# A change to a kernel

A Trainium2 kernel in raw Bass. Each change is traced through the code before it is run; then its result is given, and at the end why.

## The inputs

The reference program's inputs, by name, type and shape:

~~~text
x: float32 [8, 256, 128]
cond_8: float32 [8, 8]
L0_cond_W_base: float32 [128, 128]
L0_cond_b_base: float32 [128]
L0_cond_As: float32 [8, 16, 128]
L0_cond_Bs: float32 [8, 128, 16]
L0_ffn_ln1_w: float32 [128]
L0_ffn_ln1_b: float32 [128]
L0_ffn_ln2_w: float32 [128]
L0_ffn_ln2_b: float32 [128]
L0_ffn_smha_sim: float32 [128, 8]
L0_ffn_smha_gates: float32 [8]
L0_ffn_q_proj: float32 [8, 128, 128]
L0_ffn_k_proj: float32 [8, 128, 128]
L0_ffn_v_proj: float32 [8, 128, 128]
L0_ffn_o_proj: float32 [8, 128, 128]
L0_ffn_moe_sim: float32 [128, 8]
L0_ffn_moe_gates: float32 [8]
L0_ffn_w1: float32 [8, 128, 128]
L0_ffn_w2: float32 [8, 128, 128]
L1_cond_W_up: float32 [8, 256, 128]
L1_cond_b_up: float32 [8, 256]
L1_cond_W_gate: float32 [8, 256, 128]
L1_cond_b_gate: float32 [8, 256]
L1_cond_W_down: float32 [8, 128, 256]
L1_cond_b_down: float32 [8, 128]
L1_ffn_wg: float32 [128, 16]
L1_ffn_bg: float32 [16]
L1_ffn_w1: float32 [16, 128, 32]
L1_ffn_b1: float32 [16, 32]
L1_ffn_w2: float32 [16, 32, 128]
L1_ffn_b2: float32 [16, 128]
L1_ffn_gamma: float32 [128]
L1_ffn_beta: float32 [128]
L2_cond_skill_gate: float32 [8, 128, 512]
L2_cond_skill_up: float32 [8, 128, 512]
L2_cond_skill_down: float32 [8, 512, 128]
L2_cond_shared_gate: float32 [128, 512]
L2_cond_shared_up: float32 [128, 512]
L2_cond_shared_down: float32 [512, 128]
L2_ffn_phi_w: float32 [2048, 128]
L2_ffn_phi_b: float32 [2048]
L2_ffn_expert_w: float32 [64, 128, 128]
L2_ffn_expert_b: float32 [64, 128]
L3_cond_weight: float32 [8, 128, 128]
L3_cond_mask: float32 [128, 128]
L3_cond_bias: float32 [128]
L3_ffn_Wq: float32 [128, 128]
L3_ffn_Wk_c: float32 [128, 32]
L3_ffn_Wv_c: float32 [128, 32]
L3_ffn_Wk: float32 [32, 128]
L3_ffn_Wv: float32 [32, 128]
L3_ffn_Wo: float32 [128, 128]
L3_ffn_W_shared_in: float32 [128, 512]
L3_ffn_W_shared_out: float32 [256, 128]
L3_ffn_W1_shared: float32 [128, 512]
L3_ffn_W2_experts: float32 [8, 256, 128]
L3_ffn_Wg_gate: float32 [128, 2]
L3_ffn_We_gate: float32 [128, 8]
L3_ffn_group_bias: float32 [2]
L3_ffn_expert_bias: float32 [8]
L3_ffn_norm1_w: float32 [128]
L3_ffn_norm2_w: float32 [128]
~~~

## The kernel

This version passes the check below. Parts that the changes do not touch are left out, as marked.

~~~python
import numpy as np
import concourse.bass as bass
from concourse import mybir
from contextlib import ExitStack
F32 = mybir.dt.float32
BF16 = mybir.dt.bfloat16
U32 = mybir.dt.uint32
I32 = mybir.dt.int32
ALU = mybir.AluOpType
ACT = mybir.ActivationFunctionType
X = mybir.AxisListType.X
P = 128
T = 256
K = 2
NB = 8
U = 2
NI = NB // U
E = 8
# ... lines 19 to 24 left out
DC = 32
HALF = 1024
# ... lines 27 to 32 stand in the diff
def _constants():
    cols = []
    def put(name, a):
        a = np.asarray(a, np.float32)
        full = np.zeros((P, a.shape[1]), np.float32)
        full[:a.shape[0]] = a
        at = sum(c.shape[1] for c in cols)
        CONSTS[name] = (at, at + a.shape[1], a.shape[0])
        cols.append(full)
    k = np.arange(P)
    put("ident", np.eye(P))
# ... lines 44 to 49 stand in the diff
    ang = np.arange(T, dtype=np.float32)[:, None] * inv[None]
    d = k % DH
# ... lines 52 to 58 stand in the diff
    put("selP", (np.arange(64)[:, None] % PSLOT == k[None] % PSLOT))
    put("selG", ((k[:, None] % 32 < 8) & (k[:, None] % 4 == np.arange(4 * P)[None] // P)))
# ... lines 61 to 65 left out
NBF = CONSTS["ones3"][1] - NF32
ORDER_A = {
# ... lines 68 to 74 stand in the diff
    GTR1.2 MH1.2 SPR1.2 O1.3 MOE.2 GTR0.4 NT1.3 UG0.2 SPR0.4 LOG1.3 COND.5 UG1.2 MH0.3 DN.2 MH1.3 NT0.5 QK.4
    GTR1.3 L1G.2 LOG0.5 SPR1.3 VT.4 SC.4 MOE.3 PT.4 GTR0.5 UG0.3 AT.4 SPR0.5 COND.6 O1.4 UG1.3 QK.5 DN.3 NT1.4
    SC.5 L1G.3 NT0.6 LOG1.4 VT.5 PT.5 MH0.4 GTR1.4 MH1.4 AT.5 LOG0.6 SPR1.4 O1.5 MOE.4 GTR0.6 NT1.5 UG0.4 SPR0.6
    LOG1.5 COND.7 UG1.4 MH0.5 MH1.5 DN.4 QK.6 L1G.4 GTR1.5 NT0.7 SC.6 SPR1.5 VT.6 PT.6 LOG0.7 MOE.5 AT.6 GTR0.7
# ... lines 79 to 85 stand in the diff
    QKC.4 GTR1.3 LX.2 VC.4 GX0.5 EX.4 PTC.4 GTR0.5 SI0.3 RW0.5 RW1.5 SI1.3 QKC.5 DN.3 AF1.4 AF0.6 EX.5 LX.3
    GX1.4 VC.5 PTC.5 GU0.4 GTR1.4 GU1.4 GX0.6 GTR0.6 AF1.5 SI0.4 RW0.6 RW1.6 SI1.4 GU0.5 GU1.5 GX1.5 DN.4 QKC.6
# ... lines 88 to 94 stand in the diff
    S8B0.3 GB0.4 S8B1.3 S8M0.2 GE0.4 S8M1.2 LN1.3 NH1.3 X1.2 HM0.2 GA1.3 LN0.5 S8A0.4 HM1.2 S8A1.4 NH0.5 GB1.3
    GE1.3 LA.2 L1.2 S8M0.3 GA0.5 S8M1.3 GB0.5 MXA.4 GE0.5 X1.3 S8B0.4 S8B1.4 S8A0.5 HM0.3 S8A1.5 LN0.6 LN1.4
# ... lines 97 to 208 left out
class Signals:
    def __init__(self, sem):
        self.stores_left = sem("stores_left")
# ... lines 212 to 223 stand in the diff
        self.inputs1 = sem("inputs1")
# ... lines 225 to 266 left out
        self.l1_diff = sem("l1_diff")
# ... lines 268 to 274 stand in the diff
        self.parts_stored = sem("parts_stored")
# ... lines 276 to 365 left out
def build(nc, A, out):
    with ExitStack() as ctx:
# ... lines 368 to 371 left out
        PS = [ctx.enter_context(nc.psum_tensor(f"ps{u}", [P, 4, 512], F32)) for u in range(U)]
        PF = [PS[u][:, :, :].rearrange("p b c -> p (b c)") for u in range(U)]
        cst = sb("cst", [P, NF32])
        cbf = sb("cbf", [P, NBF], BF16)
        cpart = sb("cpart", [P, 2])
        condc = sb("condc", [P, NB, E])
        def con(name):
            a, b, rows = CONSTS[name]
# ... lines 380 to 382 left out
        ident, identb = con("ident"), sb("identb", [P, P], BF16)
        ones = con("ones")
# ... lines 385 to 391 stand in the diff
                n = int(np.prod(shape[1:]))
# ... lines 393 to 404 left out
        cond = sb("cond", [P, NB, E])
        top = sb("top", [P, NB, 8])
        idx = sb("idx", [P, NB, 8], U32)
        sumb = sb("sumb", [P, NB])
        wsel = sb("wsel", [P, NB, 2])
        x2R, uR = sb("x2R", [P, NB, T]), sb("uR", [P, NB, T])
# ... lines 411 to 423 left out
        yT = per_stream("yT", [P, K, P])
# ... lines 425 to 441 stand in the diff
        def gate_pairs(shape):
# ... lines 443 to 450 stand in the diff
        lnst, lnmv, lnva, lnrs = (gate_pairs(w) for w in ([P, K, 6], [P, K, 2], [P, K], [P, K]))
        gl_, gd, gs_, gm_ = (gate_pairs([P, K, E]) for _ in range(4))
        gss, grn, glow, gtop = (gate_pairs([P, K]) for _ in range(4))
# ... lines 454 to 460 stand in the diff
        attT = [ta([P, 384]) for _ in range(U)]
        h1 = [ta([P, 2, T]) for _ in range(U)]
# ... lines 463 to 564 left out
                step(name, int(b))
# ... lines 566 to 598 stand in the diff
            def step_a(n, b):
                u = b % 2
                if n == "LE":
                    e = sp.value_load(idx[0:1, b, 0:1], min_val=0, max_val=E - 1)
                    if b >= 2:
                        sp.wait_ge(s.y1_ready, at(b - 2))
                    sp.dma_start(wexp[u], A["l1_experts"][e]).then_inc(second[u], 16)
            walk(ORDER_A["SP"], step_a)
            sp.wait_ge(s.a_done, 1)
            def step_b(n, b):
                u = b % 2
                if n == "LOAD":
                    chosen = [sp.value_load(idx[0:1, b, m:m + 1], min_val=0, max_val=E - 1) for m in range(2)]
                    if b >= 2:
                        sp.wait_ge(s.uC_mm, at(b - 2))
                    for m in range(2):
                        sp.dma_start(skw[u][:, m], A["skills"][chosen[m]]).then_inc(second[u], 16)
# ... lines 616 to 619 left out
                if n == "EBD":
                    sp.wait_ge(s.xt_added, 4 * NB)
                    sp.wait_ge(s.mcT_ready, NB)
                    sp.wait_ge(s.selp_loaded, 16)
                    for dst, n in c_loads:
                        sp.dma_start(dst, A[n]).then_inc(s.c_loaded, 16)
                    for dst, n in d_loads:
                        sp.dma_start(dst, A[n]).then_inc(s.d_loaded, 16)
            def step_d(n, b):
                u = b % 2
                if n == "ST":
                    sp.wait_ge(s.out_ready, at(b))
                    sp.dma_start(out[b], xC[u][:, :]).then_inc(out_stored[u], 16)
# ... lines 633 to 636 left out
            for u in range(2):
                sp.wait_ge(out_stored[u], 16 * NI)
            sp.sem_inc(s.stores_left, 1)
# ... lines 640 to 657 stand in the diff
                u = b % 2
                if n == "COND":
                    if b == 0:
# ... lines 661 to 670 stand in the diff
                        pe.wait_ge(s.nT_ready, nth("DVE", "NH0 NH1", f"NH{g}.{b}"))
                        for k in range(K):
# ... lines 673 to 678 stand in the diff
                        pe.wait_ge(s.sq_ready, nth("ACT", "AF0 AF1", f"AF{g}.{b}"))
# ... lines 680 to 683 left out
                    if n == f"GTR{g}":
                        pe.wait_ge(s.gate_ready, nth("DVE", "GE0 GE1", f"GE{g}.{b}"))
                        for k in range(K):
                            last = tr(bank[:, T + k * P:T + (k + 1) * P], gate4[g][u][:, k].rearrange("p c r -> p (c r)"), ident)
# ... lines 688 to 693 stand in the diff
                            pe.wait_ge(s.gelu_ready, at(b, 2, 1))
                        for h in range(2):
                            for c in range(4):
                                row = slice(32 * c, 32 * c + 32)
                                last = mm(wide[:, c, h * T:(h + 1) * T], selR[row, h, :], gateR[g][row, :], start=True, stop=True)
# ... lines 699 to 705 stand in the diff
                        for e in range(E):
                            if j == 0 and e % 4 == 0:
                                pe.wait_ge(s.scaled0, at(b, 2, e // 4))
                            last = mm(mid[:, j * T:(j + 1) * T], w0[w][:, e, :], S8a[u][:, e, :], start=e == 0, stop=e == E - 1)
                    last.then_inc(s.qk_mm, 1)
# ... lines 711 to 717 stand in the diff
                        for e in range(E):
# ... lines 719 to 785 left out
                if n == "L1G":
                    pe.wait_ge(s.y1_ready, at(b))
                    for k in range(K):
# ... lines 789 to 795 stand in the diff
                    pe.wait_ge(s.route_ready, 1)
# ... lines 797 to 949 left out
            def step_d(n, b):
                u = b % 2
                if n[:2] == "CL":
# ... lines 953 to 968 left out
                        last = mm(o, selPx[:, st_, :], mcR[:, b, :], start=False, stop=True)
# ... lines 970 to 975 stand in the diff
                    pe.wait_ge(s.C_ready, at(b, 4, q))
# ... lines 977 to 982 left out
                if n == "S":
                    pe.wait_ge(s.x3_ready, at(b))
                    mm(low[:, 0, T:2 * T], wb3[:, b, :], x2R[:, b, :], start=True, stop=True).then_inc(s.s_mm, 1)
                    if b == 0:
# ... lines 987 to 990 left out
                        last.then_inc(s.setup_mm, 1)
# ... lines 992 to 1129 left out
                step_d(n, b)
            walk(ORDER_BD["PE"], step_bd)
# ... lines 1132 to 1150 stand in the diff
                u = b % 2
                for g in range(2):
                    bank = (front, back)[g]
                    if n == f"AF{g}":
                        act.wait_ge(s.nT_T, nth("PE", "NT0 NT1", f"NT{g}.{b}"))
                        if b >= 2:
                            act.wait_ge(s.logit_mm, nth("PE", "LOG0 LOG1", f"LOG{g}.{b - 2}"))
# ... lines 1158 to 1163 left out
                        act.drain().then_inc(s.nC_ready, 1)
                        av(nsq[g][u][:, :], nrm[g][u][:, :], ACT.Square).then_inc(s.sq_ready, 1)
                    if n == f"GX{g}":
                        act.wait_ge(s.gdiff, nth("DVE", "GB0 GB1", f"GB{g}.{b}"))
                        av(gd[g][u], gd[g][u], ACT.Exp).then_inc(s.gexp, 1)
                    if n == f"GTR{g}":
                        act.wait_ge(s.gate_T, nth("PE", "GTR0 GTR1", f"GTR{g}.{b}"))
                        if b > 0:
                            act.wait_ge(s.gate_bc, nth("PE", "SPR0 SPR1", f"SPR{g}.{b - 1}"))
                        av(gateR[g], bank[:, T:2 * T], ACT.Copy).then_inc(s.gateT_ready, 1)
                for h in range(2):
                    if n == f"RW{h}":
                        act.wait_ge(s.gate_bc, nth("PE", "SPR0 SPR1", f"SPR0.{b}"))
                        if b >= 2:
                            act.wait_ge(s.attn_scaled, at(b - 2, 2, 1))
                        av(rwB[u][:, 4 * h:4 * h + 4, :].rearrange("p e t -> p (e t)"),
                           wide[:, 2 * h:2 * h + 2, :].rearrange("p c t -> p (c t)"), ACT.Copy).then_inc(s.gateB_ready, 1)
                    if n == f"GU{h}":
                        act.wait_ge(s.moe_hid, at(b, 2, h))
                        if b >= 2:
# ... lines 1184 to 1189 stand in the diff
                        act.wait_ge(s.score_mm, at(b - 2))
                    av(qkC[u].rearrange("p a t -> p (a t)"), mid, ACT.Copy).then_inc(s.qk_ready, 1)
                if n == "VC":
# ... lines 1193 to 1195 left out
                    av(vT[u].rearrange("p k d -> p (k d)"), tail[:, 0:T], ACT.Copy).then_inc(s.v_ready, 1)
# ... lines 1197 to 1201 left out
                if n == "PTC":
# ... lines 1203 to 1205 left out
                    av(attT[u], mid[:, 0:3 * P], ACT.Copy).then_inc(s.probT_ready, 1)
# ... lines 1207 to 1215 left out
                if n == "LX":
# ... lines 1217 to 1223 stand in the diff
                    act.wait_ge(s.l1_hid_mm, at(b, 2, h))
# ... lines 1225 to 1228 left out
            def step_b(n, b):
# ... lines 1230 to 1264 left out
                for h in range(2):
# ... lines 1266 to 1271 left out
                    if n == f"JN{h}":
                        act.wait_ge(s.xn_T, h + 1)
                        av(xnC[:, h * 1024:(h + 1) * 1024], PF[0][:, 1024:2048], ACT.Copy).then_inc(s.xn_copied, 1)
            low, scores = PS[0], PS[1]
            def step_d(n, b):
                u = b % 2
                if n[:2] == "CL":
# ... lines 1279 to 1284 left out
                    av(eC[u][:, 2 * a:2 * a + 2, :].rearrange("p a t -> p (a t)"), low[:, a % 2, :],
                       ACT.Exp).then_inc(s.eC_ready, 1)
                if n == "S":
# ... lines 1288 to 1290 left out
                    if b >= 2:
# ... lines 1292 to 1298 stand in the diff
                    if b >= 2:
                        act.wait_ge(s.attn_mm, NB + at(b - 2, 2, 1))
                    av(V3[u].rearrange("p t h d -> p (t h) d")[:, :, 0:DH], low[:, 1, 0:T].rearrange("p (h d) -> p h d", d=DH),
                       ACT.Copy).then_inc(s.v_ready, 1)
                if n == "NM":
                    act.wait_ge(s.nm_T, at(b))
                    av(nmT, scores[:, 0, 0:P].bitcast(BF16), ACT.Copy).then_inc(s.nmT_ready, 1)
# ... lines 1306 to 1348 left out
        def _(dve):
            V = nc.vector
            dr = dve.drain
            def rsqrt(y, v, t):
# ... lines 1353 to 1357 left out
                for _ in range(3):
# ... lines 1359 to 1361 left out
                    V.tensor_tensor(t, t, v, ALU.mult)
# ... lines 1363 to 1423 stand in the diff
                    full = [P, K, E]
                    if n == f"LN{g}":
                        src = bank[:, 0:T].rearrange("p (k d) -> p k d", k=K)
# ... lines 1427 to 1492 left out
                for h in range(2):
# ... lines 1494 to 1505 left out
                    if n == f"S8M{h}":
                        dve.wait_ge(s.gate_bc, nth("PE", "SPR0 SPR1", f"SPR1.{b}"))
                        V.tensor_tensor(S8m[u][:, half, :], S8m[u][:, half, :],
                                        wide[:, 2 * h:2 * h + 2, :].rearrange("p c (e t) -> p (c e) t", t=T),
# ... lines 1510 to 1515 stand in the diff
                    dr()
                    V.tensor_reduce(mx[u][:, 0:1], att[u][:, 0:P], X, ALU.max, negate=True)
                    V.tensor_reduce(mx[u][:, 1:2], att[u][:, P:3 * P], X, ALU.max, negate=True).then_inc(s.mx_ready, 1)
                if n == "X1":
                    dve.wait_ge(s.moe_mm, at(b))
                    V.tensor_tensor(x2R[:, b, :], tail[:, 0:T], x2R[:, b, :], ALU.add).then_inc(s.x1_ready, 1)
                for j in range(2):
                    if n == f"HM{j}":
                        dve.wait_ge(s.silu_ready, at(b, 2, j))
                        V.scalar_tensor_tensor(h1[u][:, j, :], tail[:, T:2 * T], wexp[u][:, 3 * T + 2 + j:3 * T + 3 + j],
                                               h1[u][:, j, :], ALU.add, ALU.mult).then_inc(s.hid1_ready, 1)
# ... lines 1527 to 1582 left out
            V.tensor_scalar(route, route, float(NB), None, ALU.mult)
# ... lines 1584 to 1590 stand in the diff
                V.match_replace(rR, rm8, rR, -1.0)
# ... lines 1592 to 1597 left out
            def step_b(n, b):
# ... lines 1599 to 1676 left out
                for h in range(2):
# ... lines 1678 to 1694 left out
                    if n == f"JA{h}":
                        dve.wait_ge(s.c_loaded, 16 * len(c_loads))
                        dve.wait_ge(s.yt_mm, h + 1)
                        V.tensor_tensor(ytl[:, 8 * h:8 * h + 8, :],
                                        high[:, 2 * h:2 * h + 2, :].rearrange("p c (t d) -> p (c t) d", d=P),
                                        ebb[:, 8 * h:8 * h + 8, :], ALU.add).then_inc(s.yt_ready, 1)
            low, scores = PS[0], PS[1]
            def step_d(n, b):
                u = b % 2
# ... lines 1704 to 1709 stand in the diff
                    dr()
                    V.tensor_tensor(csF[:, 0:512], csF[:, 0:512], csF[:, 512:1024], ALU.add)
                    dr()
                    V.tensor_tensor(csumS[:, :], csF[:, 0:T], csF[:, T:2 * T], ALU.add).then_inc(s.csum_ready, 1)
# ... lines 1714 to 1716 left out
                if n in ("CN0", "CN1", "CN2", "CN3"):
# ... lines 1718 to 1721 left out
                    V.tensor_tensor(some, some, rC.unsqueeze(1).to_broadcast([P, 4, T]), ALU.mult).then_inc(s.C_ready, 1)
                if n == "X3":
                    dve.wait_ge(s.Y_mm, at(b))
                    V.tensor_tensor(x3, x3, low[:, 1, 0:T], ALU.add).then_inc(s.x3_ready, 1)
# ... lines 1726 to 1817 left out
                if n == "RR":
# ... lines 1819 to 1821 left out
                    V.tensor_tensor(yF.rearrange("p k d -> p (k d)"), yF.rearrange("p k d -> p (k d)"), rsumT,
                                    ALU.add).then_inc(s.y3_ready, 1)
# ... lines 1824 to 1828 left out
                if n == "OUT":
# ... lines 1830 to 1832 left out
                    V.tensor_tensor(xC[u][:, :], x3, low[:, 3, 0:T], ALU.add).then_inc(s.out_ready, 1)
# ... lines 1834 to 1836 left out
            walk(ORDER_BD["DVE"], step_bd)
# ... lines 1838 to 1844 stand in the diff
            def step_a(n, b):
                u = b % 2
                for g in range(2):
                    if n == f"RA{g}":
                        pool.wait_ge(s.zn_stats, nth("DVE", "LN0 LN1", f"LN{g}.{b}"))
                        G.tensor_scalar(lnva[g][u], lnmv[g][u][:, :, 1], EPS, None, ALU.add)
                        pool.drain()
                        G.tensor_tensor(lnrs[g][u], lnva[g][u], half_neg, ALU.pow).then_inc(s.zn_rstd, 1)
                    if n == f"RG{g}":
# ... lines 1854 to 1860 stand in the diff
                        if j < 2:
                            G.tensor_tensor(phib, phib, phib_parts[:, j, :], ALU.subtract)
                            pool.drain()
                    pool.dma_start(phib_d.rearrange("j (p q) -> p j q", q=16), phib_parts[:, :, :]).then_inc(s.parts_stored, 16)
                if n == "PX":
                    pool.wait_ge(s.consts_bf, 1)
                    G.tensor_copy(selPx[0:64], con("selP").unsqueeze(1).to_broadcast([64, ST, P]))
                    pool.drain()
                    G.memset(mcR[64:67, :, :], 1.0)
                    pool.drain()
# ... lines 1871 to 1876 left out
            pool.drain().then_inc(s.phib_ready, 1)
# ... lines 1878 to 1880 left out
            def step_b(n, b):
                u = b % 2
                if n == "RSZ":
                    pool.wait_ge(s.zn_stats, 2 * NB + at(b))
                    G.tensor_scalar(varz[u], mv[u][:, :, 1], EPS, None, ALU.add)
                    pool.drain()
                    G.tensor_tensor(rstd[u][:, :], varz[u], half_neg, ALU.pow).then_inc(s.zn_rstd, 1)
                for h in range(2):
                    half = slice(8 * h, 8 * h + 8)
                    if n == f"JR{h}":
                        pool.wait_ge(s.xn_pre, h + 1)
                        G.tensor_scalar(var16[:, half], mv16[:, half, 1], EPS, None, ALU.add)
                        pool.drain()
                        G.tensor_tensor(rstd16[:, half], var16[:, half], neg16, ALU.pow).then_inc(s.yr_ready, 1)
# ... lines 1895 to 1900 stand in the diff
                    w = w3raw[:, b:b + 1, :].to_broadcast(batches)
                    G.tensor_tensor(wb3[:, :, :] if b == 0 else w3y[:, :, :], w, y, ALU.mult)
                if n == "WA" and b > 0:
                    pool.drain()
                    G.tensor_tensor(wb3[:, :, :], wb3[:, :, :], w3y[:, :, :], ALU.add)
                if n == "VZ":
# ... lines 1907 to 1910 left out
                    pool.drain()
                    for c in range(2):
                        G.memset(V3[c][:, :, :, DH:DH + 1], 1.0)
                    pool.drain().then_inc(s.wb3_ready, 1)
            def step_d(n, b):
                u = b % 2
                if n == "CSA":
# ... lines 1918 to 1920 left out
                    G.tensor_tensor(csA, eC[u][:, 0:4, :].rearrange("p a t -> p (a t)"),
                                    eC[u][:, 4:8, :].rearrange("p a t -> p (a t)"), ALU.add).then_inc(s.cs_pool, 1)
                if n == "CSB":
                    pool.wait_ge(s.eC_ready, at(b, 8, 5))
# ... lines 1925 to 1930 stand in the diff
                    G.tensor_tensor(qm[u], qR.unsqueeze(1).to_broadcast([P, 4, T]),
                                    con("headg").unsqueeze(2).to_broadcast([P, 4, T]), ALU.mult).then_inc(s.qm_ready, 1)
                if n == "RS1":
                    pool.wait_ge(s.ss1_ready, at(b))
                    G.tensor_scalar(msq, ss, 1.0 / P, RMS_EPS, ALU.mult, ALU.add)
                    pool.drain()
                    G.tensor_tensor(rs1, msq, half_neg, ALU.pow).then_inc(s.rs1_ready, 1)
                if n == "RS2":
                    pool.wait_ge(s.ss2_ready, at(b))
                    G.tensor_scalar(msq2, ss2, 1.0 / P, RMS_EPS, ALU.mult, ALU.add)
                    pool.drain()
# ... lines 1942 to 1948 left out
def kernel(**kw):
# ... lines 1950 to 1953 left out
    rows = lambda a: np.ascontiguousarray(np.broadcast_to(a.reshape(1, -1), (P, a.size)))
    mid = lambda a: np.ascontiguousarray(a.transpose(1, 0, 2))
    l1, l2, l3 = "L1_ffn_", "L2_cond_", "L3_ffn_"
# ... lines 1957 to 1976 left out
    A_np = {
        "x": v["x"].transpose(0, 2, 1),
# ... lines 1979 to 1991 stand in the diff
        "l1b1": v[l1 + "b1"].reshape(4, P).T, "l1b2": pairs,
# ... lines 1993 to 2008 left out
    A = {n: nc.dram_tensor("in_" + n, a.shape, F32, kind="ExternalInput").ap() for n, a in A_np.items()}
# ... lines 2010 to 2013 left out
~~~

## The check

Each version is built for the chip and then run in the instruction-level simulator with its race detector on. The run must end, and the outputs must be finite and agree with the reference within bounds. A version can fail by a data race, a semaphore race, a deadlock, NaN or inf, wrong values, a read of memory that it has not written, or a refusal by the build. The simulator fills memory that was never written with NaN and refuses most reads of bytes that still belong to an earlier tile.

## Change 1, to the kernel above

~~~diff
--- before.py
+++ after.py
@@ -27,6 +27,7 @@
 NSLOT = 64
 PSLOT = 32
 ST = 16
+HEADW = 4 * P + NB + 4 + 4 * 8 + 2 * 16
 SCALE0 = float(1.0 / np.sqrt(np.float32(P)))
 SCALE3 = float(1.0 / np.sqrt(np.float32(DH)))
 CONSTS = {}
@@ -44,6 +45,7 @@
     put("ones", np.ones((P, P)))
     put("causal", np.concatenate([np.where(k[None] <= k[:, None], 0, NEG), np.zeros((P, P)),
                                   np.where(k[None] <= k[:, None], 0, NEG)], 1))
+    put("selR", (k[:, None] % 32 == 2 * (k[:, None] // 32) + np.arange(2 * P)[None] // P))
     put("samep", (k[:, None] % PSLOT == k[None] % PSLOT))
     pair = np.arange(0, DH, 2, dtype=np.float32) / np.float32(DH)
     inv = (np.float32(1.0) / np.float32(10000.0) ** pair).astype(np.float32)
@@ -52,7 +54,6 @@
     put("cos", np.cos(ang)[:, d // 2].T)
     put("sin", np.sin(ang)[:, d // 2].T * np.where(d % 2 == 0, -1, 1)[:, None])
     put("headg", (k[:, None] % 32 // DH == np.arange(4)[None]))
-    put("selR", (k[:, None] % 32 == 2 * (k[:, None] // 32) + np.arange(2 * P)[None] // P))
     c8 = np.arange(8 * P)[None]
     put("selM", (k[:, None] % 32 == 16 * (c8 // (4 * P)) + 4 * (c8 % (4 * P) // P) + c8 % P // 32))
     put("selD", (np.arange(64)[:, None] % 32 == np.arange(HALF)[None] // PSLOT))
@@ -68,7 +69,7 @@
     "SP": """
     LE.0 LE.1 LE.2 LE.3 LE.4 LE.5 LE.6 LE.7""",
     "PE": """
-    COND.0 NT0.0 LOG0.0 GTR0.0 COND.1 SPR0.0 NT0.1 QK.0 LOG0.1 SC.0 VT.0 PT.0 GTR0.1 AT.0 SPR0.1 COND.2 O1.0
+    COND.0 WM.0 NT0.0 LOG0.0 GTR0.0 COND.1 SPR0.0 NT0.1 QK.0 LOG0.1 SC.0 VT.0 PT.0 GTR0.1 AT.0 SPR0.1 COND.2 O1.0
     QK.1 VT.1 NT1.0 SC.1 NT0.2 LOG1.0 LOG0.2 PT.1 MH0.0 AT.1 MH1.0 GTR1.0 SPR1.0 O1.1 MOE.0 GTR0.2 NT1.1 UG0.0
     COND.3 SPR0.2 LOG1.1 UG1.0 MH0.1 NT0.3 MH1.1 DN.0 QK.2 LOG0.3 GTR1.1 L1G.0 SC.2 SPR1.1 VT.2 PT.2 GTR0.3 AT.2
     MOE.1 SPR0.3 O1.2 UG0.1 QK.3 UG1.1 NT1.2 COND.4 SC.3 DN.1 LOG1.2 L1G.1 MH0.2 NT0.4 VT.3 PT.3 LOG0.4 AT.3
@@ -79,7 +80,7 @@
     UG0.5 SPR0.7 O1.6 UG1.5 QK.7 DN.5 NT1.6 SC.7 L1G.5 LOG1.6 VT.7 PT.7 MH0.6 AT.7 MH1.6 GTR1.6 SPR1.6 O1.7
     MOE.6 NT1.7 UG0.6 LOG1.7 MH0.7 UG1.6 MH1.7 GTR1.7 DN.6 SPR1.7 L1G.6 MOE.7 UG0.7 UG1.7 DN.7 L1G.7""",
     "ACT": """
-    AF0.0 GX0.0 GTR0.0 RW0.0 RW1.0 AF0.1 QKC.0 EX.0 GX0.1 VC.0 PTC.0 GTR0.1 RW0.1 RW1.1 QKC.1 VC.1 AF1.0 AF0.2
+    AF0.0 GX0.0 RX.0 GTR0.0 RW0.0 RW1.0 AF0.1 CV.0 QKC.0 EX.0 GX0.1 VC.0 PTC.0 GTR0.1 RW0.1 RW1.1 QKC.1 VC.1 AF1.0 AF0.2
     EX.1 PTC.1 GX1.0 GU0.0 GU1.0 GTR1.0 GX0.2 GTR0.2 AF1.1 SI0.0 RW0.2 RW1.2 SI1.0 GU0.1 AF0.3 GX1.1 GU1.1 DN.0
     QKC.2 GTR1.1 LX.0 GX0.3 EX.2 VC.2 PTC.2 GTR0.3 RW0.3 RW1.3 SI0.1 QKC.3 SI1.1 AF1.2 DN.1 EX.3 LX.1 AF0.4
     GX1.2 GU0.2 VC.3 PTC.3 GTR1.2 GU1.2 GX0.4 GTR0.4 AF1.3 SI0.2 RW0.4 RW1.4 SI1.2 GU0.3 DN.2 GU1.3 GX1.3 AF0.5
@@ -88,7 +89,7 @@
     GTR1.5 AF0.7 LX.4 EX.6 VC.6 PTC.6 GX0.7 GTR0.7 SI0.5 RW0.7 RW1.7 SI1.5 QKC.7 DN.5 AF1.6 EX.7 LX.5 GX1.6 VC.7
     PTC.7 GU0.6 GU1.6 GTR1.6 AF1.7 SI0.6 GU0.7 GX1.7 SI1.6 GTR1.7 GU1.7 DN.6 LX.6 SI0.7 SI1.7 DN.7 LX.7""",
     "DVE": """
-    LN0.0 NH0.0 GA0.0 GB0.0 GE0.0 LN0.1 S8A0.0 NH0.1 S8A1.0 GA0.1 MXA.0 GB0.1 GE0.1 S8B0.0 S8B1.0 S8A0.1 LN0.2
+    LN0.0 WB.0 NH0.0 WF.0 GA0.0 GB0.0 RCA.0 GE0.0 LN0.1 RCB.0 S8A0.0 NH0.1 S8A1.0 GA0.1 MXA.0 GB0.1 GE0.1 S8B0.0 S8B1.0 S8A0.1 LN0.2
     S8A1.1 NH0.2 LN1.0 NH1.0 MXA.1 GA1.0 GB1.0 GA0.2 GE1.0 S8B0.1 GB0.2 S8B1.1 S8M0.0 GE0.2 S8M1.0 LN1.1 NH1.1
     X1.0 LN0.3 HM0.0 GA1.1 S8A0.2 NH0.3 S8A1.2 HM1.0 GB1.1 GE1.1 GA0.3 LA.0 GB0.3 MXA.2 S8M0.1 GE0.3 S8M1.1 L1.0
     S8B0.2 S8B1.2 X1.1 S8A0.3 S8A1.3 LN1.2 HM0.1 NH1.2 HM1.1 LN0.4 MXA.3 GA1.2 NH0.4 LA.1 GB1.2 L1.1 GE1.2 GA0.4
@@ -212,12 +213,13 @@
         self.setup_loaded = sem("setup_loaded")
         self.w0_loaded = sem("w0_loaded")
         self.consts_loaded = sem("consts_loaded")
+        self.spread_loaded = sem("spread_loaded")
+        self.qk_loaded = sem("qk_loaded")
         self.cond_diff = sem("cond_diff")
         self.consts_bf = sem("consts_bf")
         self.setup_ready = sem("setup_ready")
         self.setup_mm = sem("setup_mm")
         self.weff_ready = sem("weff_ready")
-        self.sim_ready = sem("sim_ready")
         self.sig_exp = sem("sig_exp")
         self.route_cond_ready = sem("route_cond_ready")
         self.inputs0 = sem("inputs0")
@@ -268,7 +270,6 @@
         self.l1_exp = sem("l1_exp")
         self.route_ready = sem("route_ready")
         self.route_T = sem("route_T")
-        self.route_copied = sem("route_copied")
         self.mask_ready = sem("mask_ready")
         self.b_loaded = sem("b_loaded")
         self.phib_ready = sem("phib_ready")
@@ -385,7 +386,6 @@
         cos, sin = con("cos"), con("sin")
         arena_words = 35382
         arena = sb("arena", [P, arena_words])
-        cbf_f32 = arena[:, arena_words - NBF:arena_words]
         def region(first=0):
             at = [first]
             def take(shape, dt=F32):
@@ -425,17 +425,21 @@
         sqC = per_stream("sqC", [P, T])
         ta = region(NB * P + 2 * HALF + 8 * P + 4 + 2 * P + 2 + 12 * P)
         w0 = {n: ta([P, E, P]) for n in ("q", "k", "v", "o", "w1", "w2")}
-        ascat, bscat, wbaseT = ta([P, P]), ta([P, P]), ta([P, P])
-        bbase = ta([P, P])
-        w16 = ta([P, NB])
+        head = ta([P, HEADW])
+        head_at = [0]
+        def in_head(n):
+            head_at[0] += n
+            return head[:, head_at[0] - n:head_at[0]]
+        ascat, bscat, wbaseT, bbase = (in_head(P) for _ in range(4))
+        w16, lnp = in_head(NB), in_head(4)
+        sims = [in_head(E) for _ in range(2)]
+        gsig = [in_head(E) for _ in range(2)]
+        wg1, bg1 = in_head(16), in_head(16)
+        assert head_at[0] == HEADW
         bsw = ta([P, NB, P])
         weff = ta([P, NB, P])
-        lnp = ta([P, 4])
-        sims = [ta([P, E]) for _ in range(2)]
         simsq = ta([P, 2, E])
         simn, simt = ta([P, 2 * E]), ta([P, 2 * E])
-        gsig = [ta([P, E]) for _ in range(2)]
-        wg1, bg1 = ta([P, 16]), ta([P, 16])
         EXPW = 3 * T + 5
         wexp = [ta([P, EXPW]) for _ in range(U)]
         hsT = [yT[0][:, :, :], yT[1][:, :, :], ta([P, K, P])]
@@ -443,8 +447,8 @@
             return [[ta(shape) for _ in range(U)] for _ in range(2)]
         nhT = [nT, [xC[u][:, :].rearrange("p (k d) -> p k d", k=K) for u in range(U)]]
         nrm, nsq = [nC, x1C], [sqC, y1C]
-        gate_words = bsw.rearrange("p b o -> p (b o)")
-        gate4 = [[bsw[:, 4 * g + 2 * u:4 * g + 2 * u + 2, :].rearrange("p k (c r) -> p k c r", c=4) for u in range(U)]
+        gate_words = ta([P, NB * P])
+        gate4 = [[gate_words[:, (2 * g + u) * T:(2 * g + u + 1) * T].rearrange("p (k c r) -> p k c r", k=K, c=4) for u in range(U)]
                  for g in range(2)]
         gateR = [ta([P, T]) for _ in range(2)]
         selR = con("selR").rearrange("k (h p) -> k h p", h=2)
@@ -454,7 +458,9 @@
         l1s, l1d, l1m, l1t = ta([P, K, 16]), ta([P, K, 16]), ta([P, K, 8]), ta([P, K])
         rwB = [ta([P, E, T]) for _ in range(U)]
         S8a = [ta([P, E, T]) for _ in range(U)]
-        S8m = [ta([P, E, T]) for _ in range(U)]
+        both8m = ta([P, U * E * T])
+        S8m = [both8m[:, u * E * T:(u + 1) * E * T].rearrange("p (e t) -> p e t", e=E) for u in range(U)]
+        cbf_f32 = both8m[:, 0:NBF]
         qkC = [ta([P, 2, T]) for _ in range(U)]
         vT = [ta([P, K, P]) for _ in range(U)]
         att = [ta([P, 384]) for _ in range(U)]
@@ -566,33 +572,32 @@
         def nth(engine, steps, word):
             words = ORDER_A[engine].split()
             return sum(w.split(".")[0] in steps.split() for w in words[:words.index(word) + 1])
-        setup_loads = []
-        def arriving(dst, name):
-            setup_loads.append((dst, A[name]))
         w0_loads = [(w0[n], "L0_" + k) for n, k in (("q", "q_proj"), ("k", "k_proj"), ("v", "v_proj"), ("o", "o_proj"),
                                                     ("w1", "w1"), ("w2", "w2"))]
-        arriving(cst[:, :], "consts_f")
-        for dst, n in ((ascat, "As"), (bscat, "Bs"), (wbaseT, "W_baseT"), (bbase, "b_base"), (w16, "cond16"),
-                       (lnp, "ln"), (sims[0], "smha_sim"), (sims[1], "moe_sim"), (gsig[0], "smha_gates"),
-                       (gsig[1], "moe_gates"), (wg1, "wg1"), (bg1, "bg1"), (cond[:, :, :], "cond_bc"),
-                       (condc[:, :, :], "cond_bc")):
-            arriving(dst, n)
+        FIRST = CONSTS["causal"][0]
+        SPREAD = CONSTS["samep"][0]
         b_loads = [(l1w1, "l1w1"), (l1w2, "l1w2"), (l1b1, "l1b1"), (l1b2, "l1b2"), (l1g, "l1g"), (shw, "shared"),
                    (phiC, "phiC"), (phib, "phib"), (w3raw[:, :, :], "w3"), (mask3[:, :], "mask3")]
         c_loads = [(ebb, "expert_b")]
         d_loads = [(b3c, "bias3"), (wq, "Wq"), (wqs, "Wqs"), (wk, "Wk"),
                    (wks, "Wks"), (wkcT, "Wk_cT"), (wvcT, "Wv_cT"), (wv, "Wv"), (wo3, "Wo"), (wsi, "W_si"), (w1s, "W1_s"),
                    (wso, "W_so"), (w2e, "W2_e"), (wge, "Wge"), (bge, "bge"), (n1w, "n1w"), (n2w, "n2w")]
+        all_b = 16 * (len(b_loads) + 1)
         block = ctx.enter_context(nc.Block())
         @block.sync
         def _(sp):
-            for dst, src in setup_loads:
-                sp.dma_start(dst, src).then_inc(s.setup_loaded, 16)
-            sp.dma_start(x2R[:, 0, :], A["x"][0]).then_inc(s.inputs0, 16)
-            for b in range(1, NB):
-                sp.dma_start(x2R[:, b, :], A["x"][b]).then_inc(s.inputs1, 16)
-            for dst, src in w0_loads:
+            sp.dma_start(head, A["head"]).then_inc(s.setup_loaded, 16)
+            sp.dma_start(cst[:, 0:FIRST], A["consts_f"][:, 0:FIRST]).then_inc(s.setup_loaded, 16)
+            for dst, src in w0_loads[:2]:
+                sp.dma_start(dst, A[src]).then_inc(s.qk_loaded, 16)
+            for dst in (cond, condc):
+                sp.dma_start(dst[:, :, :], A["cond_bc"]).then_inc(s.spread_loaded, 16)
+            sp.dma_start(cst[:, FIRST:SPREAD], A["consts_f"][:, FIRST:SPREAD]).then_inc(s.spread_loaded, 16)
+            sp.dma_start(cbf_f32, A["consts_b"]).then_inc(s.consts_loaded, 16)
+            sp.dma_start(cpart[:, :], A["consts_p"]).then_inc(s.consts_loaded, 16)
+            for dst, src in w0_loads[2:]:
                 sp.dma_start(dst, A[src]).then_inc(s.w0_loaded, 16)
+            sp.dma_start(cst[:, SPREAD:], A["consts_f"][:, SPREAD:]).then_inc(s.b_loaded, 16)
             for dst, n in b_loads:
                 sp.dma_start(dst, A[n]).then_inc(s.b_loaded, 16)
             sp.wait_ge(s.route_cond_ready, 1)
@@ -640,18 +645,12 @@
         @block.tensor
         def _(pe):
             mm, tr = nc.tensor.matmul, nc.tensor.transpose
-            all_setup = 16 * len(setup_loads)
-            pe.wait_ge(s.setup_loaded, all_setup)
+            pe.wait_ge(s.setup_loaded, 32)
             pe.wait_ge(s.setup_ready, 1)
-            for h in range(2):
-                last = mm(PF[0][:, h * 512:(h + 1) * 512], ascat,
-                          bsw[:, 4 * h:4 * h + 4, :].rearrange("p b o -> p (b o)"), start=True, stop=True)
-            last.then_inc(s.setup_mm, 1)
+            mm(PF[0][:, 0:P], ascat, bsw[:, 0, :], start=True, stop=True).then_inc(s.setup_mm, 1)
             pe.wait_ge(s.setup_ready, 2)
-            mm(PF[1][:, 0:2 * E], ones, simsq.rearrange("p a e -> p (a e)"), start=True, stop=True).then_inc(s.setup_mm, 1)
+            mm(PF[0][:, 3 * 512:3 * 512 + 2 * E], ones, simsq.rearrange("p a e -> p (a e)"), start=True, stop=True).then_inc(s.setup_mm, 1)
             pe.wait_ge(s.weff_ready, 1)
-            pe.wait_ge(s.sim_ready, 1)
-            pe.wait_ge(s.consts_bf, 1)
             wide, narrow = PS[0], PS[1]
             front, back, mid, tail = (narrow[:, j, :] for j in range(4))
             def step_a(n, b):
@@ -661,10 +660,16 @@
                         pe.wait_ge(s.inputs0, 16)
                     else:
                         pe.wait_ge(s.inputs1, 16 * (NB - 1))
+                        pe.wait_ge(s.weff_ready, 3)
                         pe.wait_ge(s.gateT_ready, nth("ACT", "GTR0 GTR1", f"GTR0.{b - 1}"))
                     for k in range(K):
                         last = mm(front[:, k * P:(k + 1) * P], x2R[:, b, k * P:(k + 1) * P], weff[:, b, :], start=True, stop=True)
                     last.then_inc(s.cond0_mm, 1)
+                if n == "WM":
+                    pe.wait_ge(s.setup_ready, 3)
+                    for lo, hi in ((1, 4), (4, 8)):
+                        last = mm(PF[0][:, lo * P:hi * P], ascat, bsw[:, lo:hi, :].rearrange("p b o -> p (b o)"), start=True, stop=True)
+                    last.then_inc(s.setup_mm, 1)
                 for g in range(2):
                     bank = (front, back)[g]
                     if n == f"NT{g}":
@@ -673,6 +678,8 @@
                             last = tr(bank[:, T + k * P:T + (k + 1) * P], nhT[g][u][:, k, :], ident)
                         last.then_inc(s.nT_T, 1)
                     if n == f"LOG{g}":
+                        if b == 0:
+                            pe.wait_ge(s.weff_ready, 2)
                         pe.wait_ge(s.nC_ready, nth("ACT", "AF0 AF1", f"AF{g}.{b}"))
                         for k in range(K):
                             mm(bank[:, k * 16:k * 16 + E], nrm[g][u][:, k * P:(k + 1) * P], sims[g], start=True, stop=True)
@@ -688,6 +695,9 @@
                         last.then_inc(s.gate_T, 1)
                     if n == f"SPR{g}":
                         pe.wait_ge(s.gateT_ready, nth("ACT", "GTR0 GTR1", f"GTR{g}.{b}"))
+                        if g == 0 and b == 0:
+                            pe.wait_ge(s.spread_loaded, 16 * 3)
+                            pe.wait_ge(s.weff_ready, 3)
                         if g == 0 and b >= 2:
                             pe.wait_ge(s.hid_scaled, at(b - 2, 2, 1))
                         if g == 1:
@@ -699,7 +709,7 @@
                         last.then_inc(s.gate_bc, 1)
                 if n == "QK":
                     if b == 0:
-                        pe.wait_ge(s.w0_loaded, 16 * len(w0_loads))
+                        pe.wait_ge(s.qk_loaded, 32)
                     else:
                         pe.wait_ge(s.attn_scaled, at(b - 1, 2, 1))
                     for j, w in enumerate(("q", "k")):
@@ -711,7 +721,7 @@
                 if n == "VT":
                     pe.wait_ge(s.scaled0, at(b, 2, 1))
                     if b == 0:
-                        pe.wait_ge(s.w0_loaded, 16 * len(w0_loads))
+                        pe.wait_ge(s.w0_loaded, 16 * len(w0_loads[2:]))
                     if b >= 2:
                         pe.wait_ge(s.l1_diff, at(b - 2))
                     for k in range(K):
@@ -789,7 +799,8 @@
                         last = mm(tail[:, k * 16:(k + 1) * 16], uR[:, b, k * P:(k + 1) * P], wg1, start=True, stop=True)
                     last.then_inc(s.l1_logit_mm, 1)
             walk(ORDER_A["PE"], step_a)
-            pe.wait_ge(s.b_loaded, 16 * len(b_loads))
+            pe.wait_ge(s.b_loaded, all_b)
+            pe.wait_ge(s.consts_bf, 1)
             pe.wait_ge(s.a_done, 1)
             for b in range(NB):
                 if b == 3:
@@ -970,6 +981,8 @@
                     last.then_inc(s.cl_mm, 1)
                 if n == "CSUM":
                     pe.wait_ge(s.csum_ready, at(b))
+                    if b == 0:
+                        pe.wait_ge(s.b_loaded, all_b)
                     mm(low[:, 0, 0:T], con("samep"), csumS[:, :], start=True, stop=True).then_inc(s.csum_mm, 1)
                 if n[0] == "Y":
                     q = int(n[1])
@@ -1132,19 +1145,13 @@
         @block.scalar
         def _(act):
             av = nc.scalar.activation
-            act.dma_start(cbf_f32, A["consts_b"]).then_inc(s.consts_loaded, 16)
-            act.dma_start(cpart[:, :], A["consts_p"]).then_inc(s.consts_loaded, 16)
-            act.wait_ge(s.consts_loaded, 32)
-            av(cbf[:, :], cbf_f32, ACT.Copy)
-            act.wait_ge(s.setup_loaded, 16 * len(setup_loads))
-            av(identb[:, :], ident, ACT.Copy).then_inc(s.consts_bf, 1)
+            act.dma_start(x2R[:, 0, :], A["x"][0]).then_inc(s.inputs0, 16)
+            for b in range(1, NB):
+                act.dma_start(x2R[:, b, :], A["x"][b]).then_inc(s.inputs1, 16)
+            act.wait_ge(s.setup_loaded, 32)
             for g in range(2):
                 last = av(gsig[g], gsig[g], ACT.Exp, scale=-1.0)
             last.then_inc(s.sig_exp, 1)
-            act.wait_ge(s.cond_diff, 1)
-            av(cond[:, :, :], cond[:, :, :], ACT.Exp)
-            av(wsel[:, :, :], wsel[:, :, :], ACT.Exp).then_inc(s.sig_exp, 1)
-            act.drain()
             wide, narrow = PS[0], PS[1]
             front, back, mid, tail = (narrow[:, j, :] for j in range(4))
             def step_a(n, b):
@@ -1184,6 +1191,14 @@
                             act.wait_ge(s.moe_mm, at(b - 2))
                         av(S8m[u][:, 4 * h:4 * h + 4, :].rearrange("p e t -> p (e t)"),
                            wide[:, 2 * h:2 * h + 2, :].rearrange("p c t -> p (c t)"), ACT.Gelu).then_inc(s.gelu_ready, 1)
+                if n == "RX":
+                    act.wait_ge(s.cond_diff, 1)
+                    av(cond[:, :, :], cond[:, :, :], ACT.Exp)
+                    av(wsel[:, :, :], wsel[:, :, :], ACT.Exp).then_inc(s.sig_exp, 1)
+                if n == "CV":
+                    act.wait_ge(s.consts_loaded, 32)
+                    av(cbf[:, :], cbf_f32, ACT.Copy)
+                    av(identb[:, :], ident, ACT.Copy).then_inc(s.consts_bf, 1)
                 if n == "QKC":
                     act.wait_ge(s.qk_mm, at(b))
                     if b >= 2:
@@ -1217,7 +1232,7 @@
                     act.wait_ge(s.l1_diff, at(b))
                     av(l1d, l1d, ACT.Exp).then_inc(s.l1_exp, 1)
             walk(ORDER_A["ACT"], step_a)
-            act.wait_ge(s.b_loaded, 16 * len(b_loads))
+            act.wait_ge(s.b_loaded, all_b)
             low, high = PS[0], PS[1]
             for b in range(NB):
                 for h in range(2):
@@ -1292,7 +1307,7 @@
                         act.wait_ge(s.o_mm, NB + at(b - 2))
                     av(sC[u][:, :], low[:, 0, T:2 * T], ACT.Identity, bias=b3c).then_inc(s.sC_ready, 1)
                     if b == 0:
-                        act.wait_ge(s.setup_mm, 3)
+                        act.wait_ge(s.setup_mm, 4)
                         av(wkv.rearrange("p a d -> p (a d)"), scores[:, 2, 0:3 * P], ACT.Copy).then_inc(s.weff3_ready, 1)
                 if n == "V":
                     act.wait_ge(s.v_mm, NB + at(b))
@@ -1363,61 +1378,68 @@
                     dr()
                     V.scalar_tensor_tensor(y, t, 1.5, y, ALU.add, ALU.mult)
                 dr()
-            dve.wait_ge(s.setup_loaded, 16 * len(setup_loads))
-            for b in range(NB):
-                last = V.tensor_scalar(bsw[:, b, :], bscat, w16[:, b:b + 1], 2.0, ALU.mult, ALU.mult)
-            last.then_inc(s.setup_ready, 1)
+            dve.wait_ge(s.setup_loaded, 32)
+            V.tensor_scalar(bsw[:, 0, :], bscat, w16[:, 0:1], 2.0, ALU.mult, ALU.mult).then_inc(s.setup_ready, 1)
             for g in range(2):
                 last = V.tensor_tensor(simsq[:, g, :], sims[g], sims[g], ALU.mult)
             last.then_inc(s.setup_ready, 1)
-            for b in range(NB):
-                V.max(top[:, b, :], cond[:, b, :])
-            dr()
-            for b in range(NB):
-                V.max_index(idx[:, b, :], top[:, b, :], cond[:, b, :])
-            dr()
-            bcE = [P, NB, E]
-            V.tensor_tensor(cond[:, :, :], cond[:, :, :], top[:, :, 0:1].to_broadcast(bcE), ALU.subtract)
-            V.tensor_tensor(wsel[:, :, :], top[:, :, 0:2], top[:, :, 0:1].to_broadcast([P, NB, 2]), ALU.subtract)
-            dr().then_inc(s.cond_diff, 1)
-            dve.wait_ge(s.sig_exp, 2)
-            V.reduce_sum(sumb[:, :], cond[:, :, :], X)
-            dr()
-            V.reciprocal(sumb[:, :], sumb[:, :])
-            dr()
-            V.tensor_tensor(wsel[:, :, :], wsel[:, :, :], sumb[:, :].unsqueeze(2).to_broadcast([P, NB, 2]), ALU.mult)
-            dr()
-            V.reduce_sum(sumb[:, :], wsel[:, :, :], X)
-            dr()
-            V.reciprocal(sumb[:, :], sumb[:, :])
-            dr()
-            V.tensor_tensor(wsel[:, :, :], wsel[:, :, :], sumb[:, :].unsqueeze(2).to_broadcast([P, NB, 2]), ALU.mult)
-            dr()
-            V.tensor_scalar(top[:, :, 2:4], wsel[:, :, :], 1.0 / 12, None, ALU.mult)
-            dr()
-            V.scalar_tensor_tensor(wsel[:, :, :], wsel[:, :, :], 1.0 - 1.0 / 12, top[:, :, 2:4], ALU.mult, ALU.add)
-            dr().then_inc(s.route_cond_ready, 1)
+            dve.wait_ge(s.sig_exp, 1)
             for g in range(2):
                 V.tensor_scalar(gsig[g], gsig[g], 1.0, None, ALU.add)
             dr()
             for g in range(2):
                 V.reciprocal(gsig[g], gsig[g])
-            dr()
             dve.wait_ge(s.setup_mm, 1)
-            V.tensor_tensor(weff, PF[0][:, 0:1024].rearrange("p (b o) -> p b o", b=NB),
-                            wbaseT.unsqueeze(1).to_broadcast([P, NB, P]), ALU.add)
-            dr().then_inc(s.weff_ready, 1)
+            V.tensor_tensor(weff[:, 0, :], PF[0][:, 0:P], wbaseT, ALU.add).then_inc(s.weff_ready, 1)
             dve.wait_ge(s.setup_mm, 2)
-            V.tensor_scalar(simn, PF[1][:, 0:2 * E], 1e-24, None, ALU.max)
+            V.tensor_scalar(simn, PF[0][:, 3 * 512:3 * 512 + 2 * E], 1e-24, None, ALU.max)
             rsqrt(simsq.rearrange("p a e -> p (a e)"), simn, simt)
             for g in range(2):
-                V.tensor_tensor(sims[g], sims[g], simsq[:, g, :], ALU.mult)
-            dr().then_inc(s.sim_ready, 1)
+                last = V.tensor_tensor(sims[g], sims[g], simsq[:, g, :], ALU.mult)
+            last.then_inc(s.weff_ready, 1)
             wide, narrow = PS[0], PS[1]
             front, back, mid, tail = (narrow[:, j, :] for j in range(4))
             def step_a(n, b):
                 u = b % 2
                 hs = hsT[b % 3]
+                bcE = [P, NB, E]
+                if n == "WB":
+                    for j in range(1, NB):
+                        last = V.tensor_scalar(bsw[:, j, :], bscat, w16[:, j:j + 1], 2.0, ALU.mult, ALU.mult)
+                    last.then_inc(s.setup_ready, 1)
+                if n == "WF":
+                    dve.wait_ge(s.setup_mm, 3)
+                    V.tensor_tensor(weff[:, 1:NB, :], PF[0][:, P:NB * P].rearrange("p (b o) -> p b o", b=NB - 1),
+                                    wbaseT.unsqueeze(1).to_broadcast([P, NB - 1, P]), ALU.add).then_inc(s.weff_ready, 1)
+                if n == "RCA":
+                    dve.wait_ge(s.spread_loaded, 48)
+                    for j in range(NB):
+                        V.max(top[:, j, :], cond[:, j, :])
+                    dr()
+                    for j in range(NB):
+                        V.max_index(idx[:, j, :], top[:, j, :], cond[:, j, :])
+                    dr()
+                    V.tensor_tensor(cond[:, :, :], cond[:, :, :], top[:, :, 0:1].to_broadcast(bcE), ALU.subtract)
+                    V.tensor_tensor(wsel[:, :, :], top[:, :, 0:2], top[:, :, 0:1].to_broadcast([P, NB, 2]), ALU.subtract)
+                    dr().then_inc(s.cond_diff, 1)
+                if n == "RCB":
+                    dve.wait_ge(s.sig_exp, 2)
+                    V.reduce_sum(sumb[:, :], cond[:, :, :], X)
+                    dr()
+                    V.reciprocal(sumb[:, :], sumb[:, :])
+                    dr()
+                    V.tensor_tensor(wsel[:, :, :], wsel[:, :, :], sumb[:, :].unsqueeze(2).to_broadcast([P, NB, 2]), ALU.mult)
+                    dr()
+                    V.reduce_sum(sumb[:, :], wsel[:, :, :], X)
+                    dr()
+                    V.reciprocal(sumb[:, :], sumb[:, :])
+                    dr()
+                    V.tensor_tensor(wsel[:, :, :], wsel[:, :, :], sumb[:, :].unsqueeze(2).to_broadcast([P, NB, 2]), ALU.mult)
+                    dr()
+                    V.tensor_scalar(top[:, :, 2:4], wsel[:, :, :], 1.0 / 12, None, ALU.mult)
+                    dr()
+                    V.scalar_tensor_tensor(wsel[:, :, :], wsel[:, :, :], 1.0 - 1.0 / 12, top[:, :, 2:4], ALU.mult, ALU.add)
+                    dr().then_inc(s.route_cond_ready, 1)
                 for g in range(2):
                     bank = (front, back)[g]
                     ps = bank[:, 0:32].rearrange("p (k c) -> p k c", k=K)
@@ -1510,6 +1532,8 @@
                                         ALU.mult).then_inc(s.hid_scaled, 1)
                 if n == "MXA":
                     dve.wait_ge(s.score_mm, at(b))
+                    if b == 0:
+                        dve.wait_ge(s.spread_loaded, 48)
                     if b >= 2:
                         dve.wait_ge(s.prob_T, at(b - 2))
                     V.scalar_tensor_tensor(att[u], mid[:, 0:3 * P], SCALE0, con("causal"), ALU.mult, ALU.add)
@@ -1584,7 +1608,7 @@
             dr().then_inc(s.route_ready, 1)
             dve.wait_ge(s.route_T, 1)
             V.tensor_copy(rR, PF[0][:, 0:T])
-            dr().then_inc(s.route_copied, 1)
+            dr()
             for _ in range(T // 2 // 8):
                 V.max(rm8, rR)
                 dr()
@@ -1704,6 +1728,8 @@
                 x3 = x2R[:, b, :]
                 if n == "CSUM":
                     dr()
+                    if b == 0:
+                        dve.wait_ge(s.b_loaded, all_b)
                     dve.wait_ge(s.cs_pool, at(b, 2, 1))
                     dve.wait_ge(s.eC_ready, at(b, 8, 7))
                     V.tensor_tensor(csF, csA, eC[u][:, 12:16, :].rearrange("p a t -> p (a t)"), ALU.add)
@@ -1838,7 +1864,6 @@
         @block.gpsimd
         def _(pool):
             G = nc.gpsimd
-            pool.wait_ge(s.setup_mm, 1)
             G.memset(neg16, -0.5)
             G.memset(gate_words, 0.0)
             pool.drain()
@@ -1854,7 +1879,7 @@
                         pool.wait_ge(s.ss_ready, nth("DVE", "GA0 GA1", f"GA{g}.{b}"))
                         G.tensor_tensor(grn[g][u], gss[g][u], half_neg, ALU.pow).then_inc(s.rn_ready, 1)
                 if n == "PH":
-                    pool.wait_ge(s.b_loaded, 16 * len(b_loads))
+                    pool.wait_ge(s.b_loaded, all_b)
                     for j in range(3):
                         G.tensor_copy(phib_parts[:, j, :], phib)
                         pool.drain()
@@ -1895,6 +1920,7 @@
                 batches = [P, NB, P]
                 if n == "W":
                     if b == 0:
+                        pool.wait_ge(s.spread_loaded, 48)
                         G.tensor_tensor(w3raw[:, :, :], w3raw[:, :, :], mask3[:, :].unsqueeze(1).to_broadcast([P, E, P]), ALU.mult)
                     pool.drain()
                     y = condc[:, :, b:b + 1].to_broadcast(batches)
@@ -1925,6 +1951,8 @@
                     pool.drain()
                     G.tensor_tensor(csA, csA, eC[u][:, 8:12, :].rearrange("p a t -> p (a t)"), ALU.add).then_inc(s.cs_pool, 1)
                 if n == "QM":
+                    if b == 0:
+                        pool.wait_ge(s.b_loaded, all_b)
                     pool.wait_ge(s.rope_done, at(b, 4, 1))
                     if b >= 2:
                         pool.wait_ge(s.st_mm, at(b - 2, 4, 3))
@@ -1979,13 +2007,13 @@
         "L0_q_proj": mid(f["ffn_q_proj"]), "L0_k_proj": mid(f["ffn_k_proj"]), "L0_v_proj": mid(f["ffn_v_proj"]),
         "L0_o_proj": mid(f["ffn_o_proj"]), "L0_w1": mid(f["ffn_w1"]), "L0_w2": mid(f["ffn_w2"]),
         "consts_f": ca[:, :NF32], "consts_b": ca[:, NF32:NF32 + NBF], "consts_p": ca[:, NF32 + NBF:],
-        "As": f["cond_As"].reshape(P, P), "Bs": f["cond_Bs"].transpose(0, 2, 1).reshape(P, P),
-        "W_baseT": f["cond_W_base"].T, "b_base": rows(f["cond_b_base"]),
-        "cond16": np.repeat(v["cond_8"].T, 16, axis=0),
-        "ln": np.stack([f["ffn_ln1_w"], f["ffn_ln1_b"], f["ffn_ln2_w"], f["ffn_ln2_b"]], 1),
-        "smha_sim": f["ffn_smha_sim"], "moe_sim": f["ffn_moe_sim"],
-        "smha_gates": rows(f["ffn_smha_gates"]), "moe_gates": rows(f["ffn_moe_gates"]),
-        "wg1": v[l1 + "wg"], "bg1": rows(v[l1 + "bg"]), "cond_bc": rows(v["cond_8"]).reshape(P, NB, E),
+        "head": np.concatenate([
+            f["cond_As"].reshape(P, P), f["cond_Bs"].transpose(0, 2, 1).reshape(P, P), f["cond_W_base"].T,
+            rows(f["cond_b_base"]), np.repeat(v["cond_8"].T, 16, axis=0),
+            np.stack([f["ffn_ln1_w"], f["ffn_ln1_b"], f["ffn_ln2_w"], f["ffn_ln2_b"]], 1),
+            f["ffn_smha_sim"], f["ffn_moe_sim"], rows(f["ffn_smha_gates"]), rows(f["ffn_moe_gates"]),
+            v[l1 + "wg"], rows(v[l1 + "bg"])], 1),
+        "cond_bc": rows(v["cond_8"]).reshape(P, NB, E),
         "l1_experts": experts, "skills": skills, "shared": shared,
         "l1w1": v[l1 + "w1"].transpose(1, 0, 2).reshape(P, 4, P),
         "l1w2": v[l1 + "w2"].reshape(4, P, P).transpose(1, 0, 2),
~~~

### Trace

1. Hunks in order.
   - HEADW is new.
   - `selR` moves between `causal` and `samep`.
   - Orders gain PE WM, ACT RX and CV, DVE WB, WF, RCA and RCB.
   - Signals gain `spread_loaded`, `qk_loaded`; lose `sim_ready`, `route_copied`.
   - `cbf_f32` moves from the arena's tail into the S8m storage `both8m`.
   - `head` packs eleven small inputs; `gate_words` leaves bsw.
   - Loads are split over five semaphores; x loads move to the ACT queue; `all_b` counts one more load.
   - PE splits the weff matmul and puts the sim product in PF[0] bank 3; COND, LOG, SPR, QK, VT and CSUM get new waits.
   - ACT's and DVE's set-up goes into steps; its `setup_mm` wait becomes 4.
   - MXA, CSUM, Pool W and QM get new waits; Pool loses its `setup_mm` wait.
   - The host builds "head".

2. Does the packed head line up? HEADW = 512 + 8 + 4 + 32 + 32 = 588. Takes: four of 128, 8, 4, two of 8, two of 8, 16, 16 = 588, so the assert holds. The host concatenates As, Bs, W_base.T, b_base, cond16, ln, both sims, both gates, wg, bg: same order, same widths, 128 rows each. One DMA writes all of it.

3. Constants. `ident` is 0:128, `ones` 128:256, `causal` 256:640, `selR` 640:896. FIRST = 256 and SPREAD = 896. The three DMAs write 0:256, 256:896 and 896 onward, disjoint. The definition of NF32 is left out; if it were tied to selR's end the last slice would be empty, but no printed line shows that.

4. Load counts, since the Trainium skill warns that partial counts on a shared DMA semaphore prove nothing.
   - `setup_loaded`: 2 loads, waits 32.
   - `qk_loaded`: 2, waits 32.
   - `spread_loaded`: cond, condc, cst slice, waits 48.
   - `consts_loaded`: 2, waits 32.
   - `w0_loaded`: 4, wait `16 * len(w0_loads[2:])` = 64.
   - `b_loaded`: 1 + 10, `all_b` = 176.
   - `inputs1`: 7, waits 112.
   
   Every printed wait asks for the full total, so none can be met by a different mix of increments.

5. Who reads each late load first?
   - selR: SPR0.0 waits `spread_loaded, 16 * 3`; SPR1.0 follows on PE.
   - causal: MXA.0 waits 48.
   - condc: Pool W with b == 0 waits 48. cond: RCA waits 48.
   - samep: PE waits `all_b` both before phase B and at CSUM.
   - headg: QM waits `all_b`.
   - cos/sin: the rope lines are left out, but they lie in the last phase, behind PE's phase B wait.
   - w0 v, o, w1, w2: VT.0 waits 64 and precedes O1.0, MH0.0 and MOE.0 in PE's order.

6. Semaphore ladder of set-up.
   - DVE raises `setup_ready` at bsw[0] (1), simsq (2), WB (3).
   - PE raises `setup_mm` at the first product (1), sims (2), WM (3), step S (4); ACT now waits 4 there.
   - DVE raises `weff_ready` at weff[0] (1), sims (2), WF (3).
   - `sig_exp`: gate Exp (1), RX (2).
   
   Each semaphore has one producing engine in program order, so no wait is satisfied by a rival.

7. Does the new interleaving close a cycle? By hand:
   - PE COND.0 needs `weff_ready` 1 and `inputs0`. DVE LN0.0 follows, then WB gives `setup_ready` 3. PE WM gives `setup_mm` 3, then NT0.0 waits for NH0.0.
   - NH0.0 precedes WF on DVE and needs only Pool's rstd. WF then finds `setup_mm` 3 already reached.
   - AF0.0 on ACT, LOG0.0 on PE (`weff_ready` 2 already given), GA0.0, GB0.0, then GX0.0 on ACT.
   - RCA waits only for loads and raises `cond_diff`; RX follows GX0.0 and raises `sig_exp` 2.
   - GE0.0 follows RCA and needs GX0.0, already past. PE GTR0.0, then ACT GTR0.0. COND.1 needs that and `weff_ready` 3. LN0.1, then RCB with `sig_exp` 2.
   - SP waits `route_cond_ready` only after all initial loads are issued.
   
   No cycle appears; the ladder runs to RCB.

8. PSUM. The first product uses PF[0] columns 0:128 in bank 0; the sim product uses 1536:1552 in bank 3. WM writes 128:512 in bank 0 and 512:1024 in bank 1, each inside one bank. Could WM strike bank 0 while DVE reads weff[0]'s source? PE has waited `weff_ready` 1, raised by that read. Could it clear wanted accumulation bits? All are single matmuls with start and stop. SPR0.0 overwrites all four banks of `wide`: it waits `weff_ready` 3, after DVE's bank 3 read and WF. COND.0 uses PS[1], which the set-up no longer touches.

9. `cbf_f32` in `both8m`. The DMA arrives early; CV.0 reads it. The first S8m write is GU0.0 on ACT, far after CV.0 on the same queue, with the `act.drain()` of AF1.0 between them. S8M on DVE comes after GU. So no clobber. The capacity is 2 × 2048 = 4096 words; the named bf16 tables selM, selD, selP, selG are 1024 + 1024 + 128 + 512 = 2688, with the rest left out.

10. Does dropping PE's early `consts_bf` wait expose a read? PE now waits after walk A. The printed phase A transposes use `ident`, and Pool PX waits `consts_bf` itself. The PT and AT lines are left out.

11. `gate_words`. Pool now zeroes it with no wait. It is a separate take, so bsw is safe from it. Pool drains, then RA0.0 raises `zn_rstd`; DVE's GE0.0 writes come behind that. Slices (2g+u)·256 give 0, 256, 512, 768, each K·4·32 = 256 words.

12. Arena room, from the printed takes: start 5894; w0 6144; head 588; bsw and weff 2048; simsq, simn, simt 48; wexp 1546; hsT 256; gate_words 1024; gateR 512; statistics 80 + 256 + 32; l1 small 82; rwB, S8a, S8m 12288; qkC 1024; vT 512; att, attT 1536; h1 1024. The sum is 34894 words, 139576 bytes, against 35382 words, 141528 bytes. 488 words remain for omitted takes such as mx, which the printed uses suggest are small.

13. Same-engine hazards on DVE, where the skill warns that a missing wait reads stale data.
    - The `dr()` after the gsig reciprocal is gone, but rsqrt ends in `dr()` before any gate step reads gsig.
    - simsq is overwritten by rsqrt only after `setup_mm` 2, so PE's read is done.
    - RCA and RCB keep their drains between dependent operations.
    - `last.then_inc` on sims is consumed by PE through `weff_ready` 2.
    - RX runs two Exps and increments on the second; ACT is FIFO.

14. Removed names. The printed `sim_ready` wait is gone along with its signal; `route_copied` shows no printed wait. wsel and idx become ready later, but SP's reads still wait `route_cond_ready`.

15. Weighing. No printed fault survives. The riskiest access is the bf16 constant staging inside S8m, closed by AF1.0's `act.drain()` between CV.0 and GU0.0 on ACT; next is WM over bank 0, closed by `pe.wait_ge(s.weff_ready, 1)`. Left-over risk sits in omitted lines: NF32 and the arena's remainder. The forecast is a pass.

Verdict before the run: it passes the check (chance of passing: 75 in 100).

### Result

The version passed the check.

## Why change 1 passed

A near version failed with a data race:

~~~text
PsumBankConflict: PSUM bank conflict (core 0): PE WRITE(ps1) and the earlier DVE READ(ps1) both use PSUM bank 4, partitions 0-31, and nothing orders them: the earlier instruction is DVE instruction #9 and engine PE is only synchronized with DVE instructions through #8.
Prior Instruction I-7079 : DVE TensorScalarPtr wait:S[setup_mm]>=2 out=[dt.float32@arena_set+14690:[[35382, 128], [1, 16]]] in=[dt.float32@ps1_set:[[2048, 128], [1, 16]], 0.000000000000000000000001] op0=AluOpType.max reverse0=False op1=AluOpType.bypass reverse1=False apply_transpose=False is_tensor_scalar_addr=False is_scalar_tensor_tensor=False is_tensor_tensor_scan=False negate_second_output=False 
[cut]
~~~

From that version to this one:

~~~diff
--- before.py
+++ after.py
@@ -650,5 +650,5 @@
             mm(PF[0][:, 0:P], ascat, bsw[:, 0, :], start=True, stop=True).then_inc(s.setup_mm, 1)
             pe.wait_ge(s.setup_ready, 2)
-            mm(PF[1][:, 0:2 * E], ones, simsq.rearrange("p a e -> p (a e)"), start=True, stop=True).then_inc(s.setup_mm, 1)
+            mm(PF[0][:, 3 * 512:3 * 512 + 2 * E], ones, simsq.rearrange("p a e -> p (a e)"), start=True, stop=True).then_inc(s.setup_mm, 1)
             pe.wait_ge(s.weff_ready, 1)
             wide, narrow = PS[0], PS[1]
@@ -1393,5 +1393,5 @@
             V.tensor_tensor(weff[:, 0, :], PF[0][:, 0:P], wbaseT, ALU.add).then_inc(s.weff_ready, 1)
             dve.wait_ge(s.setup_mm, 2)
-            V.tensor_scalar(simn, PF[1][:, 0:2 * E], 1e-24, None, ALU.max)
+            V.tensor_scalar(simn, PF[0][:, 3 * 512:3 * 512 + 2 * E], 1e-24, None, ALU.max)
             rsqrt(simsq.rearrange("p a e -> p (a e)"), simn, simt)
             for g in range(2):
~~~

The delicate place is the 16-column similarity product that DVE reads into `simn`. DVE raises `weff_ready` to 1 with `weff[:, 0, :]` and only afterwards, behind `dve.wait_ge(s.setup_mm, 2)`, reads that product. PE starts walking after `pe.wait_ge(s.weff_ready, 1)`, so that wait does not cover the read.

In the near version the product sat in `PF[1][:, 0:2 * E]`, bank 4, which is also `front`. The message names that DVE read of `ps1` as instruction #9 and says PE is synchronized only through #8. The PE write is cut; it is likely the COND.0 matmul into `front`. In the kernel before the change, `pe.wait_ge(s.sim_ready, 1)` held PE back; this change removes it.

This version puts the product at `PF[0][:, 3 * 512:3 * 512 + 2 * E]`. COND.0 writes PS[1]; WM writes columns 128 to 1023 of PF[0], banks 0 and 1. The first printed PE overwrite of bank 3 is SPR0.0, behind `pe.wait_ge(s.weff_ready, 3)`, which DVE reaches after the read.

The rule is the message's, and the Trainium skill's: two engines on one PSUM bank and quadrant must be ordered. The skill calls it a hardware error on the chip; a chip run is not run.

The trace in hindsight. The forecast was right. Step 8 decided it: COND.0 uses PS[1], "which the set-up no longer touches", and SPR0.0 waits `weff_ready` 3.

Step 1 miscounts twice. "eleven small inputs" is twelve, and "five semaphores" is six on the SP queue, as step 4 lists. Step 7's "already reached" is not assured: nothing printed orders NH0.0 after WM, so WF may have to wait, harmlessly.

Step 12's 34894 words and 488 left recount correctly. Step 15 ranks the staging in S8m first and omits the bank 3 move.

Steps 3 (NF32), 5 (the rope lines), 7 (what NH0.0 needs), 9 (S8B's writes), 10 (PT and AT) and 12 (omitted takes) rest on left-out lines; the pass settles these for the simulator's check.

To carry over. When a set-up wait such as `sim_ready` is dropped so that PE starts earlier, check each DVE read of PSUM that comes after the semaphore value PE now waits for, and find which later PE write first reuses that bank and which wait covers it.
